# A change to a kernel

A Trainium2 kernel in raw Bass. Each change is traced through the code before it is run; then its result is given, and at the end why.

## The inputs

From the reference program:

~~~python
kernel_name = 'mk_decoder_preln_d2_seqx_r8_e65f01'
~~~

The reference program's inputs, by name, type and shape:

~~~text
x: float32 [16, 128, 128]
ctx_1024: float32 [16, 128, 128]
L0_attn_q_heads: float32 [128, 128]
L0_attn_k_heads: float32 [128, 128]
L0_attn_v_heads: float32 [128, 128]
L0_attn_output_proj: float32 [128, 128]
L0_xattn_Wq: float32 [128, 512]
L0_xattn_Wk: float32 [128, 512]
L0_xattn_Wv: float32 [128, 512]
L0_xattn_Wo: float32 [512, 128]
L0_xattn_bo: float32 [128]
L0_ffn_weight: float32 [128, 128]
L1_attn_Wqkv: float32 [384, 128]
L1_attn_Wout: float32 [128, 128]
L1_xattn_Q: float32 [128, 16, 64]
L1_xattn_K: float32 [128, 16, 64]
L1_xattn_V: float32 [128, 16, 64]
L1_xattn_O: float32 [128, 16, 64]
L1_ffn_gate_w: float32 [128, 8]
L1_ffn_gate_b: float32 [8]
L1_ffn_expert_w: float32 [8, 128, 128]
L1_ffn_expert_b: float32 [8, 128]
~~~

## The kernel

This version passes the check below. Parts that the changes do not touch are left out, as marked.

~~~python
from contextlib import ExitStack
import math
import concourse.bass as bass
from concourse import mybir
F32 = mybir.dt.float32
F32R = mybir.dt.float32r
BF16 = mybir.dt.bfloat16
FP16 = mybir.dt.float16
ALU = mybir.AluOpType
ACT = mybir.ActivationFunctionType
AX_X = mybir.AxisListType.X
P = 128
NSEQ = 16
SH, SD = 16, 8
XD = 64
UNIT = 8
UN = UNIT * P
EXPERTS = 8
# ... lines 19 to 21 left out
Q_MAX = 127.0
MASKED = -1e30
# ... lines 24 to 35 stand in the diff
def since(name, first):
    return name, lambda i: i if i >= first else None
def ago(name, n):
    return name, lambda i: i - n if i >= n else None
def second(name):
    return name, lambda i: i | 1
def second_ago(name, n):
# ... lines 43 to 50 stand in the diff
        add(f"{L}.rs", "POOL", 1272, [source], [f"{L}.nm"])
        add(f"{L}.nm", "ACT", 380, [f"{L}.rs"], [f"{L}.un" if L == "ffn" else f"{L}.xT"])
# ... lines 53 to 57 left out
    def self_attention(L, source, maxima, following, loads, loads_out):
# ... lines 59 to 65 left out
        turns = [f"{L}.ex.{u}" if maxima else f"{L}.bd.{u}" for u in range(2)]
# ... lines 67 to 81 left out
        fill(f"{L}.y", 223, [f"{L}.oTe", loads_out], f"{L}.res")
        add(f"{L}.res", "DVE", 835, [f"{L}.y"], [f"{following}.rs"])
# ... lines 84 to 93 stand in the diff
        norm(L, source, [f"{L}.q.{c}" for c in range(chunks)])
        for c in range(chunks):
            fill(f"{L}.q.{c}", 893, [f"{L}.xTe", loads], f"{L}.qe.{c}", [f"{L}.s1.{c}"])
            add(f"{L}.qe.{c}", "ACT", 487, [f"{L}.q.{c}"])
# ... lines 98 to 104 stand in the diff
            add(f"{L}.wT.{c}", "ACT", 914, [f"{L}.t.{c}"], [f"{L}.pv.{c}"])
            fill(f"{L}.pv.{c}", 873, [f"{L}.wT.{c}", f"{L}.ve.{c}"], f"{L}.oTe.{c}", [f"{L}.y"])
            add(f"{L}.oTe.{c}", "ACT", 486, [f"{L}.pv.{c}"])
        fill(f"{L}.y", 893 * chunks, [f"{L}.oTe.{c}" for c in range(chunks)], f"{L}.res")
        add(f"{L}.res", "DVE", 840, [f"{L}.y", *biased], [f"{following}.rs"])
    for name, cost in (("x0", 3300), ("first", 300), ("x1", 2300), ("c0", 400), ("b_k", 700), ("b_v", 1300),
                       ("masks", 2000), ("more", 3300), ("e_k", 1400), ("e_v", 1500), ("x", 1900), ("ctx", 2400), ("self1", 800), ("cross1", 3900), ("moe", 1300)):
# ... lines 112 to 120 stand in the diff
    self_attention("self0", "self0.st", True, "cross0", "in.first", "in.more")
    add("self0.bi", "POOL", 412, ["self0.res", "in.more"], [ago("cross0.res", 2)])
    cross_attention("cross0", "self0.res", 1, "ffn", ["self0.bi"], "b_k", "b_v", "in.more")
# ... lines 124 to 128 left out
    add("ffn.res", "DVE", 875, ["ffn.y"], ["self1.rs"])
    self_attention("self1", "ffn.res", False, "cross1", "in.self1", "in.self1")
    cross_attention("cross1", "self1.res", 2, "moe", [], "e_k", "e_v", "in.cross1")
# ... lines 132 to 139 stand in the diff
    add("moe.gTe", "ACT", 167, ["moe.gT"])
    add("moe.ml", "DVE", 1150, ["moe.e", "moe.w"])
    add("moe.sm", "POOL", 3293, ["moe.ml"], ["moe.o"])
# ... lines 143 to 145 left out
TAIL = dict(PE=210, DVE=84, ACT=110, POOL=43, SP=0)
HOP = dict(PE=dict(DVE=47, ACT=97, POOL=97, SP=97, PE=0), DVE=dict(PE=155, ACT=35, POOL=80, SP=80, DVE=0),
           ACT=dict(PE=155, DVE=33, POOL=78, SP=78, ACT=0), POOL=dict(PE=215, DVE=33, ACT=34, SP=34, POOL=0),
           SP=dict(PE=100, DVE=100, ACT=100, POOL=100, SP=0))
CODES = "abcdefghijklmnopqrstuvwxyzABCDEFGHIJKLMNOPQRSTUVWXYZ0123456789"
ORDER = dict(
    PE=(
# ... lines 153 to 168 left out
    DVE=(
# ... lines 170 to 195 left out
    POOL=(
# ... lines 197 to 202 left out
    ),
    SP=(
# ... lines 205 to 211 stand in the diff
        return "32 by 32", "32 rows"
    if step in ("s1", "s2"):
        return ("32 rows",) * 2 if L == "self1" else ("64 rows",) * 2
# ... lines 215 to 218 left out
class Plan:
    def __init__(self, steps):
        self.steps = steps
        names, seen = list(steps), dict.fromkeys(steps, 0)
        self.order = {e: [] for e in TAIL}
        for engine, codes in ORDER.items():
            for a, b in zip(codes[::2], codes[1::2]):
                name = names[len(CODES) * CODES.index(a) + CODES.index(b)]
# ... lines 227 to 238 stand in the diff
            i, name = self.order[engine][at[engine]]
            s = steps[name]
            times = [idle[engine]]
            for a, which in s.needs:
# ... lines 243 to 251 stand in the diff
            assert now < math.inf
            engine = list(TAIL)[engine]
            i, name = self.order[engine][at[engine]]
            at[engine] += 1
            s = steps[name]
            cost = s.cost
            if engine == "PE":
                cost += switch(name) * (array_parts(name)[0] != parts)
# ... lines 260 to 274 stand in the diff
        self.nc, self.ctx, self.name = nc, ctx, name
        self.moments = self.sb("moments", [P, 6])
        self.mean_var = self.sb("mean_var", [P, 2])
        self.var_eps = self.sb("var_eps", [P, 1])
        self.minus_mean = self.sb("minus_mean", [P, 1])
        self.rstd = self.sb("rstd", [P, 1])
        self.xn = self.sb("xn", [P, P])
        self.stats_ready = self.sem("stats_ready")
        self.rstd_ready = self.sem("rstd_ready")
        self.xn_ready = self.sem("xn_ready")
    def sb(self, name, shape, dt=F32):
        return self.ctx.enter_context(self.nc.sbuf_tensor(f"{name}_{self.name}", shape, dt))
    def sem(self, name):
        return self.ctx.enter_context(self.nc.semaphore(f"{name}_{self.name}"))
class Attention(Stage):
    def __init__(self, nc, ctx, name, heads, units, width, chunks, maxima):
        Stage.__init__(self, nc, ctx, name)
        sb = self.sb
        self.units, self.width, self.chunks = units, width, chunks
        self.xnT = sb("xnT", [P, P])
        self.w = [sb(f"w{u}", [P, UN]) for u in range(units)]
        self.attnT = sb("attnT", [P, heads * width // P, P])
        if maxima:
            self.row_max = sb("row_max", [P, units, UNIT])
            self.diff = self.w if width == SD else [sb(f"diff{u}", [P, UN]) for u in range(units)]
            self.diff_ready = [self.sem(f"diff_ready{u}") for u in range(units)]
        else:
            self.weighed = [self.sem(f"weighed{u}") for u in range(units)]
class SelfAttention(Attention):
    def __init__(self, nc, ctx, name, maxima):
        Attention.__init__(self, nc, ctx, name, SH, 2, SD, 1, maxima)
        self.v = self.sb("v", [P, SH, 3, SD + 1])
        self.w_low = [self.sb(f"w_low{u}", [P, UN], FP16) for u in range(2)]
        self.low_ready = [self.sem(f"low_ready{u}") for u in range(2)]
        self.v_parts = self.sem("v_parts")
        self.attn = self.sb("attn", [P, P])
        self.plain = self.sb("plain", [P, P])
        self.by_head = self.sb("by_head", [P, 4, P])
        self.o_sum = self.sb("o_sum", [P, SH, SD + 1])
class CrossAttention(Attention):
    def __init__(self, nc, ctx, name, heads):
        Attention.__init__(self, nc, ctx, name, heads, heads // UNIT, XD, heads // UNIT, True)
        self.v = [self.sb(f"v{b}", [P, heads, XD]) for b in range(AHEAD[name])]
        self.kT = [self.sb(f"kT{b}", [P, heads // 2, 2, P]) for b in range(AHEAD[name] // 2)]
        self.qT = self.sb("qT", [P, heads // 2, P])
        self.e = self.diff
        self.e_sum = self.sb("e_sum", [P, self.units, UNIT])
        self.e_rec = self.sb("e_rec", [P, self.units, UNIT])
        self.max_ready = [self.sem(f"max_ready{u}") for u in range(self.units)]
        self.rec_ready = [self.sem(f"rec_ready{u}") for u in range(self.units)]
# ... lines 325 to 331 left out
def decoder(nc, t, out):
    ctx = ExitStack()
    with ctx:
        def sb(name, shape, dt=F32):
            return ctx.enter_context(nc.sbuf_tensor(name, shape, dt))
        def sem(name):
            return ctx.enter_context(nc.semaphore(name))
        def twice(name, shape):
            with nc.sbuf_tensor(name, shape, F32) as loaded_as:
# ... lines 341 to 351 stand in the diff
                filled[key] = len(filled) + 1
            else:
                scored[key] = len(scored) + 1
        def full(i, *names):
            return max(filled[i, n] for n in names)
# ... lines 357 to 371 stand in the diff
        ident_b = sb("ident_b", [P, P], BF16)
        mask = [sb(f"mask{j}", [P, 4, P], BF16) for j in range(4)]
        s_bound = sb("s_bound", [P, P])
# ... lines 375 to 394 left out
        for name, width in (("b_k", 8), ("b_v", 8), ("e_k", 16), ("e_v", 16)):
# ... lines 396 to 407 left out
        moe = Stage(nc, ctx, "moe")
        stages = dict(self0=self0, cross0=cross0, ffn=ffn, self1=self1, cross1=cross1, moe=moe)
        self0.qk_w, self0.v_w, self0.o_w = wt["a_qk"], wt["a_v"], wt["a_o"]
        self1.qk_w, self1.v_w, self1.o_w = wt["d_qk"], wt["d_v"], wt["d_o"]
        cross0.letter, cross1.letter = "b", "e"
        cross0.q_w, cross0.k_w, cross0.v_w, cross0.o_w = (wt[x] for x in ("b_q", "b_k", "b_v", "b_o"))
        cross1.q_w, cross1.k_w, cross1.v_w, cross1.o_w = (wt[x] for x in ("e_q", "e_k", "e_v", "e_o"))
# ... lines 415 to 433 left out
        g_weight = sb("g_weight", [P, P])
        g_weightT = sb("g_weightT", [P, P])
        weighted = sb("weighted", [P, EXPERTS, P])
        mix = sb("mix", [P, P])
        t_unit, t_round = weighted[:, 0, :], weighted[:, 1, :]
        bias_added = sem("bias_added")
        quant_scale = sem("quant_scale")
        units_ready = sem("units_ready")
        gate_in = sem("gate_in")
        gate_exp = sem("gate_exp")
        mixed = sem("mixed")
        stored = sem("stored")
        consts = sem("consts")
        const_b = sem("const_b")
# ... lines 448 to 481 left out
        def run(engine, do_step):
            for i, name in plan.order[engine]:
                if name == "consts":
                    continue
                L, _, rest = name.partition(".")
# ... lines 487 to 508 left out
        def _(pool):
# ... lines 510 to 552 left out
            def cut_v(L, i):
# ... lines 554 to 556 left out
                pool.drain()
                pool.tensor_tensor(L.v[:, :, 2, 0:SD], L.v[:, :, 1, 0:SD], high[:, :, 1, 0:SD], ALU.subtract)\
                    .then_inc(L.v_parts, 1)
            def low(L, i, u):
                if L is self1:
                    pool.wait_ge(L.weighed[u], i + 1)
                else:
                    pool.wait_ge(*taken(i, f"{L.name}.s1", u))
# ... lines 565 to 572 left out
            def mix_experts(i):
                pool.wait_ge(*taken(i, "moe.e"))
# ... lines 575 to 577 left out
                pool.drain()
                pool.tensor_tensor(weighted[:, 0:2, :], weighted[:, 0:2, :], weighted[:, 2:4, :], ALU.add)
                pool.drain()
                pool.tensor_tensor(weighted[:, 0, :], weighted[:, 0, :], weighted[:, 1, :], ALU.add)
                pool.drain()
                pool.tensor_tensor(mix[:], weighted[:, 0, :], x_all[:, i, :], ALU.add).then_inc(mixed, 1)
# ... lines 584 to 601 left out
        def _(act):
            def take(i, name, dst, src, **scale):
                act.wait_ge(x_full, full(i, name))
                act.activation(dst, src, ACT.Copy, **scale).then_inc(emptied(i, name)[0], 1)
            def self_qk(L, i):
                name, at = f"{L.name}.qk", 0 if L is self0 else P
                if i:
                    act.wait_ge(s_full, score(i - 1, f"{L.name}.s1" if L is self0 else f"{L.name}.s2"))
                take(i, name, L.plain[:], bank(i, name)[:, at:at + P])
                for j in range(4):
                    take(i, name, L.by_head[:, j, :], bank(i, name)[:, P - at:2 * P - at],
                         scale=head_mask[:, j:j + 1])
            def four(i, name, dst, **scale):
                take(i, name, dst, bank(i, name)[:].rearrange("p (c n) -> p c n", c=4), **scale)
            def self_exps(L, i, u):
                if L is self1:
                    act.wait_ge(*taken(i, "self1.s2", u))
                    act.activation(L.w[u][:], L.w[u][:], ACT.Exp, scale=SD ** -0.5, bias=shift[:])\
                        .then_inc(L.weighed[u], 1)
                else:
                    if i:
                        act.wait_ge(x_full, full(i - 1, f"{L.name}.pv"))
                    act.wait_ge(s_full, score(i, f"self0.t.{u}"))
                    act.activation(L.w[u][:], group(i, "self0.s1", u)[:], ACT.Exp, scale=SD ** -0.5)\
                        .then_inc(taken(i, "self0.s1", u)[0], 1)
            def cross_exps(L, i, u):
                turn = f"{L.name}.s1.{u}"
                S_ = group(i, turn)
                act.wait_ge(L.max_ready[u], i + 1)
                if i:
                    act.wait_ge(s_full, score(i - 1, f"{L.name}.t.{u}"))
# ... lines 633 to 639 stand in the diff
                    act.wait_ge(x_full, full(i - 1, f"{L.name}.pv.{u}"))
                act.wait_ge(s_full, score(i, turn))
                act.activation(L.w[u][:], group(i, turn)[:], ACT.Copy).then_inc(taken(i, turn)[0], 1)
            def normalise(L, i):
                act.wait_ge(L.rstd_ready, i + 1)
                if i and L is not ffn:
                    act.wait_ge(x_full, full(i - 1, f"{L.name}.xT"))
                act.activation(L.xn[:], x_all[:, i, :], ACT.Identity, bias=L.minus_mean[:], scale=L.rstd[:])\
                    .then_inc(L.xn_ready, 1)
            def in_units(i):
# ... lines 650 to 652 left out
                act.activation(a_unit[:], ffn.xn[:], ACT.Copy, scale=a_rec[:]).then_inc(units_ready, 1)
            def high_copy(name):
                act.wait_ge(loaded[CUT[name]], load_count(CUT[name]))
                act.activation(high_part(name), whole(name), ACT.Copy).then_inc(hi_ready[name], 1)
            def moe_parts(i):
# ... lines 658 to 660 left out
                act.activation(moe_hi[:], xT, ACT.Copy).then_inc(moe_high, 1)
            def do_step(i, name, L, step, u):
# ... lines 663 to 668 left out
                if step == "xTe":
                    fill = f"{L.name}.xT"
# ... lines 671 to 682 left out
                if step == "ve" and L.width == SD:
                    if i:
                        act.wait_ge(x_full, full(i - 1, f"{L.name}.pv"))
                    fill = f"{L.name}.v"
                    take(i, fill, L.v[:, :, 0, 0:SD], bank(i, fill)[:, 0:P].rearrange("p (h w) -> p h w", w=SD))
                if step == "ve" and L.width == XD:
                    ahead = AHEAD[L.name]
                    if i >= ahead:
                        act.wait_ge(x_full, full(i - ahead, f"{L.name}.pv.{u}"))
                    fill = f"{L.name}.v.{u}"
                    take(i, fill, L.v[i % ahead][:, UNIT * u:UNIT * (u + 1), 0:XD],
                         bank(i, fill)[:].rearrange("p (h w) -> p h w", w=XD))
                if step == "ke":
                    ahead = AHEAD[L.name]
                    if i >= ahead:
                        act.wait_ge(s_full, score((i | 1) - ahead, f"{L.name}.s1.{u}"))
                    fill, pair = f"{L.name}.k.{u}", 4 * u + 2 * (i % 2)
                    take(i, fill, L.kT[i // 2 % (ahead // 2)][:, pair:pair + 2, :, :],
                         bank(i, fill)[:].rearrange("p (c s n) -> p c s n", c=2, s=2))
                if step == "qe":
                    if i:
                        act.wait_ge(s_full, score(i - 1, f"{L.name}.s1.{u}"))
                    four(i, f"{L.name}.q.{u}", L.qT[:, 4 * u:4 * u + 4, :],
                         scale=XD ** -0.5 if L is cross0 else 1.0)
# ... lines 707 to 732 left out
        def _(dve):
            def stats(L, i, x):
# ... lines 735 to 737 left out
                dve.drain()
                dve.bn_aggr(L.mean_var[:], L.moments[:]).then_inc(L.stats_ready, 1)
            def quant_scales(i):
                dve.wait_ge(ffn.xn_ready, i + 1)
                dve.tensor_reduce(a_max[:], ffn.xn[:], AX_X, ALU.max, apply_absolute_value=True)
                dve.drain()
                dve.tensor_scalar(a_scale[:], a_max[:], Q_EPS, 1.0 / Q_MAX, ALU.add, ALU.mult)
                dve.drain()
# ... lines 746 to 751 left out
            def round_units(i):
# ... lines 753 to 757 left out
                dve.drain()
                dve.tensor_scalar(a_intT[:], units, ROUND, -ROUND, ALU.add, ALU.add)\
                    .then_inc(emptied(i, "ffn.xT")[0], 1)
            def negative_max(L, i, u):
                turn = f"{L.name}.s1.{u}"
                dve.wait_ge(s_full, score(i, turn))
                dve.tensor_reduce(L.row_max[:, u, :], group(i, turn)[:].rearrange("p (h k) -> p h k", h=UNIT), AX_X,
                                  ALU.max, negate=True).then_inc(L.max_ready[u], 1)
            def reciprocal_sums(L, i, u):
                dve.wait_ge(*taken(i, f"{L.name}.s1.{u}"))
                if i:
                    dve.wait_ge(L.diff_ready[u], i)
                dve.tensor_reduce(L.e_sum[:, u, :], L.e[u][:].rearrange("p (h k) -> p h k", h=UNIT), AX_X, ALU.add)
                dve.drain()
                dve.reciprocal(L.e_rec[:, u, :], L.e_sum[:, u, :]).then_inc(L.rec_ready[u], 1)
            def less_max(L, i, u):
                scores = group(i, f"{L.name}.s1", u)[:].rearrange("p (h k) -> p h k", h=UNIT)
                dve.wait_ge(s_full, score(i, f"{L.name}.s1"))
                if i:
                    dve.wait_ge(s_full, score(i - 1, f"{L.name}.t.{u}"))
                dve.tensor_reduce(L.row_max[:, u, :], scores, AX_X, ALU.max)
                dve.drain()
                dve.tensor_tensor(L.diff[u][:].rearrange("p (h k) -> p h k", h=UNIT), scores,
                                  L.row_max[:, u, :].unsqueeze(2).broadcast_to([P, UNIT, P]), ALU.subtract)\
                    .then_inc(L.diff_ready[u], 1)
            def bound(L, i, u):
                name = f"{L.name}.s2"
                dve.wait_ge(s_full, score(i, name))
                if i:
                    dve.wait_ge(x_full, full(i - 1, f"{L.name}.pv"))
                dve.scalar_tensor_tensor(out=L.w[u][:].rearrange("p (h q) -> p h q", h=UNIT),
                                         in0=group(i, name, u)[:].rearrange("p (h q) -> p h q", h=UNIT),
                                         scalar=-CLIP * SD ** 0.5,
                                         in1=s_bound[:].unsqueeze(1).broadcast_to([P, UNIT, P]),
                                         op0=ALU.max, op1=ALU.min).then_inc(taken(i, name, u)[0], 1)
            def self_attn(L, i):
                name = f"{L.name}.pv"
                o_rec = bank(i, name)[:, SH * 3 * (SD + 1):SH * 3 * (SD + 1) + SH]
                dve.wait_ge(x_full, full(i, name))
# ... lines 797 to 801 left out
                dve.drain()
                dve.reciprocal(o_rec, L.o_sum[:, :, SD])
                dve.drain()
# ... lines 805 to 807 left out
            def residual(L, i):
# ... lines 809 to 819 left out
                dve.drain()
                stats(after(L), i, x)
            def gate_logits(i):
# ... lines 823 to 826 left out
                dve.drain()
                dve.tensor_reduce(g_negmax[:], logits[:], AX_X, ALU.max, negate=True).then_inc(gate_in, 1)
            def gate_weights(i):
                dve.wait_ge(gate_exp, i + 1)
                dve.reciprocal(g_rec[:], g_sum[:])
                dve.drain()
                dve.tensor_scalar(g_soft[:], gates(i, 1), g_rec[:], None, ALU.mult)
                dve.tensor_scalar(gates(i, 2), gates(i, 1), g_rec[:], None, ALU.mult)
                dve.drain()
                dve.scalar_tensor_tensor(out=gates(i, 3), in0=gates(i, 2), scalar=THRESHOLD, in1=g_soft[:],
                                         op0=ALU.is_ge, op1=ALU.mult, accum_out=g_keptsum[:])
                dve.drain()
                dve.tensor_scalar(g_guarded[:], g_keptsum[:], 0.0, g_keptsum[:], ALU.is_equal, ALU.add)
                dve.drain()
                dve.reciprocal(g_rec2[:], g_guarded[:])
                dve.drain()
# ... lines 843 to 846 left out
            def weigh_experts(i):
                dve.wait_ge(s_full, score(i, "moe.e"))
                dve.wait_ge(*emptied(i, "moe.g"))
                if i:
                    dve.wait_ge(mixed, i)
                dve.tensor_tensor(weighted[:], group(i, "moe.e")[:].rearrange("p (e d) -> p e d", e=EXPERTS),
                                  g_weight[:, 0:EXPERTS].unsqueeze(2).broadcast_to([P, EXPERTS, P]), ALU.mult)\
                    .then_inc(taken(i, "moe.e")[0], 1)
            def finish(i):
                dve.wait_ge(x_full, full(i, "moe.b"))
                dve.wait_ge(mixed, i + 1)
                dve.tensor_tensor(x_all[:, i, :], bank(i, "moe.b")[:, 0:P], mix[:], ALU.add)\
# ... lines 859 to 863 left out
            def make_ternary():
# ... lines 865 to 867 left out
                dve.drain()
                dve.reciprocal(t_rec[:], t_scale[:])
                dve.drain()
                dve.tensor_scalar(t_unit, wt["f_w"][:], t_rec[:], ROUND, ALU.mult, ALU.add)
                dve.drain()
                dve.tensor_scalar(t_round, t_unit, -ROUND, 1.0, ALU.add, ALU.min)
                dve.drain()
# ... lines 875 to 917 left out
            dve.tensor_reduce(head_mask[:], head_rows[:].rearrange("p (g j) -> p j g", j=4), AX_X, ALU.max)\
                .then_inc(const_b, 1)
            dve.tensor_copy(ident_b[:], ident[:]).then_inc(const_b, 1)
# ... lines 921 to 933 stand in the diff
                    last = pe.matmul(bank(i, name)[:, P * k:P * (k + 1)], w[:, col:col + P], xT,
                                     start=True, stop=True)
# ... lines 936 to 942 stand in the diff
                    for b in range(4):
                        queries, r = slice(32 * b, 32 * (b + 1)), (b + j) % 4
                        rows = slice(32 * r, 32 * (r + 1))
                        pe.matmul(group(i, name, j // 2)[queries, 512 * (j % 2):512 * (j % 2 + 1)],
                                  ident_b[rows, rows], mask[j][rows, :, :].rearrange("p h k -> p (h k)"),
                                  start=True, stop=False)
# ... lines 949 to 955 stand in the diff
                    for half in range(2):
                        rows = slice(32 * (2 * u + half), 32 * (2 * u + half + 1))
                        last = pe.matmul(group(i, name, u)[:, 512 * half:512 * (half + 1)], L.plain[rows, :],
                                         L.by_head[rows, :, :].rearrange("p j n -> p (j n)"), start=start, stop=True)
                last.then_inc(s_full, 1)
            def cross_scores1(L, i, name, c):
                pe.wait_ge(*emptied(i, f"{L.name}.q.{c}"))
# ... lines 963 to 969 stand in the diff
                    last = pe.matmul(S_[:, at:at + P], L.qT[rows, h // 2, :],
                                     kT[rows, h // 2, i % 2, :],
                                     start=True, stop=True)
                last.then_inc(s_full, 1)
            def turn_over(L, i, name, u):
                if L is self0:
# ... lines 976 to 982 stand in the diff
                last.then_inc(s_full, 1)
            def self_pv(L, i, name):
                W1 = SD + 1
                high = v_halves(L.v).rearrange("p h s w -> p h (s w)")
                pe.wait_ge(L.v_parts, i + 1)
                room(i, name)
                for h in range(SH):
# ... lines 990 to 992 left out
                    at = 3 * W1 * h
                    pe.matmul(bank(i, name)[:, at:at + 3 * W1], halves(L.w[u][:])[:, P * k:P * (k + 1)],
                              high[:, h, :], start=True, stop=False)
                    last = pe.matmul(bank(i, name)[:, at:at + 2 * W1], L.w_low[u][:, P * k:P * (k + 1)],
                                     high[:, h, 0:2 * W1], start=False, stop=True)
                last.then_inc(x_full, 1)
            def cross_pv(L, i, name, c):
                pe.wait_ge(*emptied(i, f"{L.name}.v.{c}"))
                pe.wait_ge(*taken(i, f"{L.name}.t.{c}"))
                room(i, name)
                v = L.v[i % AHEAD[L.name]]
                for h in range(UNIT * c, UNIT * (c + 1)):
                    rows, pair = slice(XD * (h % 2), XD * (h % 2 + 1)), h % UNIT // 2
                    last = pe.matmul(bank(i, name)[rows, P * pair:P * (pair + 1)], v[:, h, :],
                                     L.w[c][:, P * place(h):P * (place(h) + 1)], start=True, stop=True)
                last.then_inc(x_full, 1)
            def two_sequences(L, i, name, c):
                pair, hi = slice(i & ~1, (i & ~1) + 2), high[f"{L.letter}_k"]
                lo, x_hi, x_lo = low[f"{L.letter}_k"], cT_hi[:, pair, :], cT_lo[:, pair, :]
                for m in range(2):
                    at = P * (4 * c + 2 * (i % 2) + m)
                    block, out_ = slice(at, at + P), bank(i, name)[:, 2 * P * m:2 * P * (m + 1)]
                    pe.matmul(out_, lo[:, block], x_hi, start=True, stop=False)
                    pe.matmul(out_, hi[:, block], x_lo, start=False, stop=False)
                    last = pe.matmul(out_, hi[:, block], x_hi, start=False, stop=True)
                last.then_inc(x_full, 1)
            def values(L, i, name, c):
                hi, lo = (w[:, 512 * c:512 * (c + 1)] for w in (high[f"{L.letter}_v"], low[f"{L.letter}_v"]))
                x_hi, x_lo = cT_hi[:, i, :], cT_lo[:, i, :]
                pe.matmul(bank(i, name)[:], x_lo, hi, start=True, stop=False)
                pe.matmul(bank(i, name)[:], x_hi, lo, start=False, stop=False)
                pe.matmul(bank(i, name)[:], x_hi, hi, start=False, stop=True).then_inc(x_full, 1)
            def project(L, i, name, n, w):
                for c in range(0, n, 4):
                    pe.wait_ge(*emptied(i, f"{L.name}.oT" if n == 1 else f"{L.name}.pv.{c // 4}"))
                room(i, name)
                for c in range(n):
                    last = pe.matmul(bank(i, name)[:, 0:P], L.attnT[:, c, :], w(c), start=c == 0, stop=c == n - 1)
                last.then_inc(x_full, 1)
            def self_step(i, name, L, step, u):
                if step == "qk":
# ... lines 1034 to 1038 left out
                    for s in range(2):
                        last = pe.matmul(bank(i, name)[:, P * s:P * (s + 1)], L.qk_w[:, s, :], L.xnT[:],
                                         start=True, stop=True)
                    last.then_inc(x_full, 1)
                if step == "v":
# ... lines 1044 to 1048 left out
                    pe.matmul(bank(i, name)[:, 0:P], L.xnT[:], L.v_w[:], start=True, stop=True).then_inc(x_full, 1)
# ... lines 1050 to 1055 left out
                if step == "oT":
                    pe.wait_ge(*emptied(i, f"{L.name}.pv"))
                    room(i, name)
                    pe.transpose(bank(i, name)[:, 0:P], L.attn[:], ident[:]).then_inc(x_full, 1)
# ... lines 1060 to 1063 left out
            def cross_step(i, name, L, step, u):
                if step in ("k", "v"):
                    if i == 0:
                        pe.wait_ge(lo_ready["ctx0"], 1)
                        pe.wait_ge(lo_ready[f"{L.letter}_{step}"], 1)
                    if i == EARLY:
                        pe.wait_ge(lo_ready["ctx1"], 1)
# ... lines 1071 to 1095 left out
            def moe_step(i, name, step):
                if step == "g":
# ... lines 1098 to 1101 left out
                    pe.matmul(bank(i, name)[:, 0:EXPERTS], moe_xnT[:], wt["m_g"][:], start=True, stop=True)\
                        .then_inc(x_full, 1)
                if step == "e":
# ... lines 1105 to 1111 stand in the diff
                                  for w in (high["m_w"], low["m_w"]))
                        pe.matmul(out_, moe_lo[:], hi, start=True, stop=False)
                        pe.matmul(out_, moe_hi[:], lo, start=False, stop=False)
                        last = pe.matmul(out_, moe_hi[:], hi, start=False, stop=True)
                    last.then_inc(s_full, 1)
                if step == "gT":
                    pe.wait_ge(*emptied(i, "moe.g"))
                    room(i, name)
                    pe.transpose(bank(i, name)[:, 0:P], g_weight[:], ident[:]).then_inc(x_full, 1)
# ... lines 1121 to 1125 left out
            def do_step(i, name, L, step, u):
                if step == "xT":
                    pe.wait_ge(units_ready if L is ffn else L.xn_ready, i + 1)
                    room(i, name)
                    pe.transpose(bank(i, name)[:, 0:P], a_unit[:] if L is ffn else L.xn[:], ident[:]).then_inc(x_full, 1)
# ... lines 1131 to 1147 left out
def kernel(**inputs):
# ... lines 1149 to 1153 left out
    def rows(v):
# ... lines 1155 to 1186 left out
~~~

## The check

Each version is built for the chip and then run in the instruction-level simulator with its race detector on. The run must end, and the outputs must be finite and agree with the reference within bounds. A version can fail by a data race, a semaphore race, a deadlock, NaN or inf, wrong values, a read of memory that it has not written, or a refusal by the build. The simulator fills memory that was never written with NaN and refuses most reads of bytes that still belong to an earlier tile.

## Change 1, to the kernel above

~~~diff
--- before.py
+++ after.py
@@ -24,12 +24,13 @@
 ROUND = 1.5 * 2.0 ** 23
 CLIP = 10.0
 SHIFT = 7 * math.log(2.0)
-X_BANKS, S_GROUPS = 4, 2
+BANKS = 8
 AHEAD = dict(cross0=6, cross1=4)
 EARLY = 4
 class Step:
-    def __init__(self, engine, cost, after, again, bank, until, parts, once):
-        self.engine, self.cost, self.bank, self.parts, self.once = engine, cost, bank, parts, once
+    def __init__(self, engine, cost, after, again, bank, until, parts, once, half):
+        self.engine, self.cost, self.bank, self.parts, self.once, self.half = engine, cost, bank, parts, once, half
+        self.width = 2 if bank == "S" else 1
         self.until = () if until is None else (until,) if isinstance(until, str) else tuple(until)
         self.needs = [since(a, 0) if isinstance(a, str) else a for a in after]
         self.needs += [ago(a, 1) if isinstance(a, str) else a for a in again]
@@ -43,8 +44,8 @@
     return name, lambda i: (i | 1) - n if i >= n else None
 def all_steps():
     steps = {}
-    def add(name, engine, cost, after=(), again=(), bank=None, until=None, parts=1, once=False):
-        steps[name] = Step(engine, cost, after, again, bank, until, parts, once)
+    def add(name, engine, cost, after=(), again=(), bank=None, until=None, parts=1, once=False, half=0):
+        steps[name] = Step(engine, cost, after, again, bank, until, parts, once, half)
     def fill(name, cost, after, until, again=(), parts=1, once=False):
         add(name, "PE", cost, after, again, "X", until, parts, once)
     def norm(L, source, users, read="xTe"):
@@ -84,10 +85,10 @@
     def keys_values(L, chunks, k_w, v_w):
         context = ["ctx0.lo", since("ctx1.lo", EARLY)]
         for c in range(chunks):
-            fill(f"{L}.k.{c}", 660, [*context, f"{k_w}.lo"], f"{L}.ke.{c}", [second_ago(f"{L}.s1.{c}", AHEAD[L])])
+            fill(f"{L}.k.{c}", 710, [*context, f"{k_w}.lo"], f"{L}.ke.{c}", [second_ago(f"{L}.s1.{c}", AHEAD[L])])
             add(f"{L}.ke.{c}", "ACT", 486, [f"{L}.k.{c}"])
         for c in range(chunks):
-            fill(f"{L}.v.{c}", 650, [*context, f"{v_w}.lo"], f"{L}.ve.{c}", [ago(f"{L}.pv.{c}", AHEAD[L])])
+            fill(f"{L}.v.{c}", 695, [*context, f"{v_w}.lo"], f"{L}.ve.{c}", [ago(f"{L}.pv.{c}", AHEAD[L])])
             add(f"{L}.ve.{c}", "ACT", 484, [f"{L}.v.{c}"])
     def cross_attention(L, source, chunks, following, biased, k_w, v_w, loads):
         keys_values(L, chunks, k_w, v_w)
@@ -98,7 +99,7 @@
         for c in range(chunks):
             add(f"{L}.s1.{c}", "PE", 893, [f"{L}.qe.{c}", second(f"{L}.ke.{c}")], [f"{L}.t.{c}"], "S", f"{L}.ex.{c}")
             add(f"{L}.mx.{c}", "DVE", 1130, [f"{L}.s1.{c}"])
-            add(f"{L}.ex.{c}", "ACT", 2060, [f"{L}.mx.{c}"], [f"{L}.t.{c}"])
+            add(f"{L}.ex.{c}", "ACT", 2060, [f"{L}.mx.{c}"], [f"{L}.t.{c}"], half=1030)
             add(f"{L}.rc.{c}", "DVE", 1401, [f"{L}.ex.{c}"])
             add(f"{L}.nz.{c}", "POOL", 1856, [f"{L}.rc.{c}"])
             add(f"{L}.t.{c}", "PE", 874, [f"{L}.nz.{c}"], (), "S", f"{L}.wT.{c}")
@@ -112,9 +113,9 @@
         add(f"in.{name}", "SP", cost, once=True)
     add("consts", "POOL", 4150, once=True)
     for name, load, engine, hi, lo in (("ctx0", "c0", "DVE", 530, 610), ("b_k", "b_k", "DVE", 530, 610),
-                                       ("b_v", "b_v", "DVE", 530, 610), ("e_k", "e_k", "POOL", 960, 1900),
-                                       ("e_v", "e_v", "POOL", 960, 1900), ("ctx1", "ctx", "POOL", 1400, 2800),
-                                       ("m_w", "moe", "POOL", 960, 1900)):
+                                       ("b_v", "b_v", "DVE", 530, 610), ("e_k", "e_k", "POOL", 960, 2390),
+                                       ("e_v", "e_v", "POOL", 960, 2370), ("ctx1", "ctx", "POOL", 1400, 3510),
+                                       ("m_w", "moe", "POOL", 960, 2300)):
         add(f"{name}.hi", "ACT", hi, [f"in.{load}", "consts"], once=True)
         add(f"{name}.lo", engine, lo, [f"{name}.hi"], once=True)
     add("self0.st", "DVE", 440, ["in.x0", "consts", since("in.x1", 1), since("in.x", EARLY)], ["self0.rs"])
@@ -132,8 +133,8 @@
     norm("moe", "cross1.res", ["moe.g", "moe.e"], "xl")
     add("moe.xl", "DVE", 215, ["moe.xTe"])
     fill("moe.g", 124, ["moe.xTe", "in.moe"], "moe.w")
-    add("moe.e", "PE", 1300, ["moe.xl", "m_w.lo"], ["moe.sm"], "S", "moe.ml")
-    add("moe.lg", "DVE", 270, ["moe.g"])
+    add("moe.e", "PE", 1385, ["moe.xl", "m_w.lo"], ["moe.sm"], "S", "moe.ml")
+    add("moe.lg", "DVE", 300, ["moe.g"])
     add("moe.ex", "ACT", 279, ["moe.lg"])
     add("moe.w", "DVE", 1650, ["moe.ex"], ["moe.ml", "moe.gT"])
     fill("moe.gT", 110, ["moe.w"], "moe.gTe", ["moe.b"])
@@ -205,7 +206,6 @@
         "aaabacadaeafagahaiajakalamanao"
     ),
 )
-BANKS = dict(X=X_BANKS, S=S_GROUPS)
 def array_parts(name):
     L, step = name.split(".")[:2]
     if step == "s1" and L == "self0":
@@ -227,12 +227,22 @@
                 self.order[engine].append((seen[name], name))
                 seen[name] += 1
         assert all(n == (1 if steps[name].once else NSEQ) for name, n in seen.items())
-        self.bank, self.turn = {}, {}
+        self.banks, self.before = {}, {}
         at, idle = dict.fromkeys(TAIL, 0), dict.fromkeys(TAIL, 0)
         ended, parts = {}, ""
-        empty = {kind: dict.fromkeys(range(n), 0) for kind, n in BANKS.items()}
-        turns = {kind: [0] * n for kind, n in BANKS.items()}
+        empty, last = [0] * BANKS, [None] * BANKS
         gives = {u: (n, k) for n, s in steps.items() for k, u in enumerate(s.until)}
+        def choose(s, asked):
+            chosen, gone = [], set()
+            for _ in s.until:
+                places = range(BANKS) if s.width == 1 else range(BANKS - 2, -1, -1)
+                places = [p for p in places if not gone & {p, p + s.width - 1}]
+                since, at_ = min(((max([asked] + empty[p:p + s.width]), n) for n, p in enumerate(places)),
+                                 default=(math.inf, 0))
+                p = places[at_] if places else 0
+                gone |= set(range(p, p + s.width))
+                chosen.append((since, list(range(p, p + s.width))))
+            return chosen
         def begin(engine):
             if at[engine] == len(self.order[engine]):
                 return math.inf
@@ -243,9 +253,8 @@
                 if which(i) is not None:
                     key = (0 if steps[a].once else which(i)), a
                     times.append(ended.get(key, math.inf) + HOP[steps[a].engine][engine])
-            if s.until:
-                times.append(sorted(empty[s.bank].values())[len(s.until) - 1])
-            return max(times)
+            asked = max(times)
+            return max([asked] + [since for since, _ in choose(s, asked)])
         left = sum(len(o) for o in self.order.values())
         for _ in range(left):
             now, engine = min((begin(e), n) for n, e in enumerate(TAIL))
@@ -260,15 +269,19 @@
                 parts = array_parts(name)[1]
             idle[engine] = now + cost
             ended[i, name] = now + cost + TAIL[engine]
-            for k in range(len(s.until)):
-                b = min((since, b) for b, since in empty[s.bank].items())[1]
-                empty[s.bank][b] = math.inf
-                self.bank[i, name, k] = b
-                self.turn[i, name, k] = (turns[s.bank][b], turns[s.bank][b] + s.parts)
-                turns[s.bank][b] += s.parts
+            self.before[i, name] = []
+            for k, (_, chosen) in enumerate(choose(s, now)):
+                self.banks[i, name, k] = chosen
+                for b in chosen:
+                    if last[b]:
+                        self.before[i, name].append(last[b])
+                    empty[b] = math.inf
             if name in gives:
                 taken, k = gives[name]
-                empty[steps[taken].bank][self.bank[i, taken, k]] = ended[i, name] + HOP[engine]["PE"]
+                for z, b in enumerate(self.banks[i, taken, k]):
+                    half = s.half and z == 0
+                    empty[b] = now + (s.half if half else cost) + TAIL[engine] + HOP[engine]["PE"]
+                    last[b] = i, name, bool(half)
         self.end = max(ended.values())
 class Stage:
     def __init__(self, nc, ctx, name):
@@ -341,11 +354,9 @@
                 pass
             return loaded_as, sb(f"{name}_lo", shape, F32R)
         plan = Plan(all_steps())
-        X = [ctx.enter_context(nc.psum_tensor(f"X{b}", [P, 512], F32)) for b in range(X_BANKS)]
-        S = [ctx.enter_context(nc.psum_tensor(f"S{g}", [P, UN], F32)) for g in range(S_GROUPS)]
+        psum = ctx.enter_context(nc.psum_tensor("psum", [P, BANKS * 512], F32))
         x_full, s_full = sem("x_full"), sem("s_full")
-        x_free = [sem(f"x_free{b}") for b in range(X_BANKS)]
-        s_free = [sem(f"s_free{g}") for g in range(S_GROUPS)]
+        used_up = {u: sem(f"used_up_{u.replace('.', '_')}") for s in plan.steps.values() for u in s.until}
         filled, scored = {}, {}
         for key in plan.order["PE"]:
             if plan.steps[key[1]].bank == "X":
@@ -357,15 +368,25 @@
         def score(i, *names):
             return max(scored[i, n] for n in names)
         def bank(i, name):
-            return X[plan.bank[i, name, 0]]
+            b = plan.banks[i, name, 0][0]
+            return psum[:, 512 * b:512 * (b + 1)]
         def gates(i, k):
             return bank(i, "moe.g")[:, 2 * EXPERTS * k:2 * EXPERTS * k + EXPERTS]
         def group(i, name, k=0):
-            return S[plan.bank[i, name, k]]
+            b = plan.banks[i, name, k][0]
+            return psum[:, 512 * b:512 * (b + 2)]
+        def use_count(i, user, half=False):
+            s = plan.steps[user]
+            if s.half:
+                return 2 * i + (1 if half else 2)
+            return readers[user] * (i + 1)
+        readers = {u: s.parts for s in plan.steps.values() for u in s.until}
         def emptied(i, name):
-            return x_free[plan.bank[i, name, 0]], plan.turn[i, name, 0][1]
+            user = plan.steps[name].until[0]
+            return used_up[user], use_count(i, user)
         def taken(i, name, k=0):
-            return s_free[plan.bank[i, name, k]], plan.turn[i, name, k][1]
+            user = plan.steps[name].until[k]
+            return used_up[user], use_count(i, user)
         x_all = sb("x_all", [P, NSEQ, P])
         cT_all, cT_lo = twice("cT_all", [P, NSEQ, P])
         ident = sb("ident", [P, P])
@@ -633,7 +654,8 @@
                 for p in range(UNIT):
                     last = act.activation(L.e[u][:, P * p:P * (p + 1)], S_[:, P * p:P * (p + 1)], ACT.Exp,
                                           bias=L.row_max[:, u, p:p + 1])
-                last.then_inc(taken(i, turn)[0], 1)
+                    if p % 4 == 3:
+                        last.then_inc(taken(i, turn)[0], 1)
             def weights_by_key(L, i, u):
                 turn = f"{L.name}.t.{u}"
                 if i:
@@ -921,13 +943,13 @@
             run("DVE", do_step)
         @block.tensor
         def _(pe):
+            waited = {}
             def room(i, name):
-                if plan.turn[i, name, 0][0]:
-                    pe.wait_ge(x_free[plan.bank[i, name, 0]], plan.turn[i, name, 0][0])
-            def room_for_scores(i, name, turns=1):
-                for k in range(turns):
-                    if plan.turn[i, name, k][0]:
-                        pe.wait_ge(s_free[plan.bank[i, name, k]], plan.turn[i, name, k][0])
+                for j, user, half in plan.before[i, name]:
+                    count = use_count(j, user, half)
+                    if waited.get(user, 0) < count:
+                        pe.wait_ge(used_up[user], count)
+                        waited[user] = count
             def four_pairs(i, name, w, c, xT):
                 for k in range(4):
                     col = P * (4 * c + k)
@@ -936,7 +958,7 @@
                 last.then_inc(x_full, 1)
             def self_scores1(L, i, name):
                 pe.wait_ge(*emptied(i, f"{L.name}.qk"))
-                room_for_scores(i, name, 2)
+                room(i, name)
                 if i == 0:
                     pe.wait_ge(masks_turned, 16 * 6)
                 for j in range(4):
@@ -949,7 +971,7 @@
                 quarters(L, i, name, False)
             def self_scores2(L, i, name):
                 pe.wait_ge(*emptied(i, f"{L.name}.qk"))
-                room_for_scores(i, name, 2)
+                room(i, name)
                 quarters(L, i, name, True)
             def quarters(L, i, name, start):
                 for u in range(2):
@@ -963,7 +985,7 @@
                 pe.wait_ge(*emptied(i | 1, f"{L.name}.k.{c}"))
                 if i:
                     pe.wait_ge(L.diff_ready[c], i)
-                room_for_scores(i, name)
+                room(i, name)
                 S_, kT = group(i, name), L.kT[i // 2 % (AHEAD[L.name] // 2)]
                 for h in range(UNIT * c, UNIT * (c + 1)):
                     rows, at = slice(XD * (h % 2), XD * (h % 2 + 1)), P * place(h)
@@ -976,7 +998,7 @@
                     S_ = group(i, f"{L.name}.s1", u)
                 else:
                     S_ = group(i, name)
-                    room_for_scores(i, name)
+                    room(i, name)
                 pe.wait_ge(L.diff_ready[u], i + 1)
                 for k in range(UNIT):
                     last = pe.transpose(S_[:, P * k:P * (k + 1)], L.diff[u][:, P * k:P * (k + 1)], ident[:])
@@ -1105,7 +1127,7 @@
                     if i == 0:
                         pe.wait_ge(lo_ready["m_w"], 1)
                     pe.wait_ge(*emptied(i, "moe.xT"))
-                    room_for_scores(i, name)
+                    room(i, name)
                     for half in range(2):
                         out_ = group(i, name)[:, 512 * half:512 * (half + 1)]
                         hi, lo = (w[:, 4 * half:4 * half + 4, :].rearrange("p e d -> p (e d)")
~~~

### Trace

**Step 1. Hunks in diff order.**
- Constants: `X_BANKS, S_GROUPS` become `BANKS = 8`. `Step` gains `half` and `width` (2 for "S", else 1).
- `add` passes `half`. Costs change for `k`, `v`, the `.lo` steps of `e_k`, `e_v`, `ctx1` and `m_w`, `moe.e` and `moe.lg`. `ex` of the cross layers gets `half=1030`.
- `Plan`: one pool of eight banks, `choose`, `self.banks`, `self.before`, `last`. `turn` is gone. `ORDER` has no hunk.
- `decoder`: one `psum` tensor [128, 4096] replaces X0..X3 and S0, S1. One semaphore `used_up_<user>` per reader step replaces the per-bank ones. `bank`, `group`, `emptied` and `taken` are rewritten, and `use_count` and `readers` are new.
- `cross_exps` increments at p = 3 and p = 7.
- PE: `room` waits on the `before` list with a `waited` memo. `room_for_scores` is removed and its printed calls are replaced.

**Step 2. PSUM space and slices.**
4096 fp32 columns are 16 KiB per partition, which the Trainium skill gives as the whole PSUM. The old tensors held 4·512 + 2·1024 = 4096 columns, so the amount is equal. `psum[:, 512 * b:512 * (b + 1)]` is one bank. A group from b covers b and b+1, and `range(BANKS - 2, -1, -1)` runs 6 to 0, so its last bank is 7.
Matmuls write `512 * half` or `P * k` slices inside a group, each within one 2 KiB bank because b·512 is a bank start. `[:]` and `[:, a:b]` now act on a sliced view instead of a tensor. The code slices views elsewhere, as in `halves(...)[:, ...]`.

**Step 3. `choose` called twice.**
`begin` calls `choose(s, asked)`, and the loop then calls `choose(s, now)` with a later time. Could the second call pick a pair that leaves none for the second user of `self0.s1`?
Say the first call chose A and B, disjoint and both free by `now`. At `now`, every free place ties at `now`, and the lowest n wins, which is the highest p. So F is at or above both A and B. The lower of A and B starts at least two below the higher one, so it is disjoint from F. A free second pair always remains.
Banks in use carry `math.inf` until their reader is placed and a release time after that, which `choose` compares, so none is taken early. When no place exists, the default gives inf and `begin` returns inf.

**Step 4. `before` and `last`.**
A bank becomes finite only in `if name in gives`, which sets `last[b]` in the same loop. So a reused bank names its latest reader, and a first use has `None` and no wait. `self.banks[i, taken, k]` uses the reader's i, which equals the fill's i.
Earlier readers of a bank are covered by the chain: the previous writer waited for them, and the latest reader follows that writer. The memo skips a wait only where PE already waited for at least that count of that semaphore. The counts are monotone and never cleared, so the skip is sound.

**Step 5. Counts by hand.**
For `cross0.s1.0` the user is `cross0.ex.0`. At i=0 p=3 makes the semaphore 1 and p=7 makes it 2. `use_count(0, user, True)` is 1 and the full count is 2. At i=7 they are 15 and 16, and at i=15 they are 31 and 32.
`reciprocal_sums` waits `taken`, which is 2i+2 and so the second increment. For `self0.qk`, `self_qk` issues five takes, and `readers` is `s.parts`, the figure the old `turns` used. The call that gives it is left out.

**Step 6. The half release.**
After p=3, can PE write the first bank while anything still reads it? Activations p = 0..3 read columns 0 to 511, which is exactly bank b. p = 4..7 read 512 to 1023, which is bank b+1. ScalarE is strict FIFO in the skill, and the increment sits on the p=3 activation itself.
DVE's `negative_max` reads both banks, but ACT waits `max_ready[u]` before p=0, so that read is over. PE then writes bank b while ACT reads b+1. The skill's PSUM collision rule concerns one bank and quadrant, so different banks are clear.
`z == 0` marks the first of `[p, p+1]`, which matches. Bank b+1 records the full count.

**Step 7. One semaphore per user: can increments of turn i+1 satisfy a wait for turn i?**
That needs two engines incrementing one `used_up`. Seen incrementers are single: ACT for takes, `ex` and `weights_by_key`, DVE for `bound`, `round_units` and `weigh_experts`. Each runs its turns in order.
The doubtful one is `moe.xT`, read by ACT (`xTe`, `moe_parts`) and by DVE (`xl`). Its increments are partly in left-out lines. If both count, ACT of i+1 could pass DVE of i only if it runs before `moe.e` of i. `norm("moe", ..., ["moe.g", "moe.e"], "xl")` names `moe.e` as a user to await before overwriting, and `moe.e` waits `emptied(i, "moe.xT")`. That closes it by the plan; the ACT wait line itself is not printed.

**Step 8. SBUF orders that old bank waits gave by accident.**
- `row_max` rewritten by `mx(i)`: s1(i) waits `diff_ready[c]` at i, which follows `rc` and thus `ex(i-1)`.
- `L.e` in `ex(i)`: waits `t(i-1)` by `score`.
- `e_sum`, `e_rec`: `dve.wait_ge(L.diff_ready[u], i)`.
- `kT`, `v`, `qT`, `w`: explicit waits on `s1` or `pv`.
- `self0.t` writes the s1 group without `room`. It waits `diff_ready[u]`, and the pair stays held until `self0.ex.u`, which reads after `score(i, "self0.t.u")`.

These stand on their own waits.

**Step 9. Deadlock.**
Every new PE wait names a reader that the plan placed earlier in its sequence, so the real waits follow one topological order. The remaining risk is in the plan itself: free banks without an adjacent pair while their holders need a later PE step, which `assert now < math.inf` would stop.
The old order kept at most four X banks and two groups held. New single fills take the lowest free bank and pairs the highest, which works against splitting. `ORDER` is left out, so this cannot be run by hand.

**Step 10. Semaphore number and names.**
About fifty users replace six semaphores. With the printed ones (18 in `Stage`, about 19 in the attention classes, the rest in `decoder`), the total looks as if it fits. No printed line still uses `x_free`, `s_free`, `plan.turn`, `X[` or `S[`. `readers` is defined before any emission calls `use_count`.

**Step 11. Weighing.**
No printed line gives a fault. The riskiest new access is PE writing the first bank after half of `ex`. It is closed by `if p % 4 == 3` together with `use_count`'s 2i+1 and the `max_ready` wait. What is left is a fragmented bank pool in the plan, or an unseen line. The forecast is that the version passes.

Verdict before the run: it passes the check (chance of passing: 83 in 100).

### Result

The version passed the check.

## Why change 1 passed

A near version was refused by the build:

~~~text
AssertionError: scalar_tensor_tensor: in1 lowers to [[128, 128], [0, 2], [0, 4], [1, 128]], which has 3 free dimensions of more than one element; the compiler back end takes at most two besides the partition dimension (contiguous dimensions merge: slice or rearrange the operand so that they do, or issue one scalar_tensor_tensor per outer index) (the compiler back end: "ScalarTensorTensor instruction requires 2D or 3D inputs")
  line 939, in _: run("DVE", do_step)
  line 499, in run: do_step(i, name, stages.get(L), step, int(u or 0))
  line 918, in do_step: bound(L, i, u)
  line 804, in bound: dve.scalar_tensor_tensor(out=L.w[u][:].rearrange("p (b h q) -> p b h q", b=2, q=P),
~~~

From that version to this one (the hunks that bear on the fault; 13 others are left out):

~~~diff
--- before.py
+++ after.py
@@ -233,4 +233,15 @@
         empty, last = [0] * BANKS, [None] * BANKS
         gives = {u: (n, k) for n, s in steps.items() for k, u in enumerate(s.until)}
+        def choose(s, asked):
+            chosen, gone = [], set()
+            for _ in s.until:
+                places = range(BANKS) if s.width == 1 else range(BANKS - 2, -1, -1)
+                places = [p for p in places if not gone & {p, p + s.width - 1}]
+                since, at_ = min(((max([asked] + empty[p:p + s.width]), n) for n, p in enumerate(places)),
+                                 default=(math.inf, 0))
+                p = places[at_] if places else 0
+                gone |= set(range(p, p + s.width))
+                chosen.append((since, list(range(p, p + s.width))))
+            return chosen
         def begin(engine):
             if at[engine] == len(self.order[engine]):
@@ -261,6 +271,5 @@
             ended[i, name] = now + cost + TAIL[engine]
             self.before[i, name] = []
-            for k in range(len(s.until)):
-                chosen = sorted(sorted(range(BANKS), key=lambda b: (empty[b], b))[:s.width])
+            for k, (_, chosen) in enumerate(choose(s, now)):
                 self.banks[i, name, k] = chosen
                 for b in chosen:
@@ -360,10 +369,11 @@
             return max(scored[i, n] for n in names)
         def bank(i, name):
-            return psum[:, plan.banks[i, name, 0][0], :]
+            b = plan.banks[i, name, 0][0]
+            return psum[:, 512 * b:512 * (b + 1)]
         def gates(i, k):
             return bank(i, "moe.g")[:, 2 * EXPERTS * k:2 * EXPERTS * k + EXPERTS]
         def group(i, name, k=0):
-            a, b = plan.banks[i, name, k]
-            return psum[:, a:b + 1:b - a, :]
+            b = plan.banks[i, name, k][0]
+            return psum[:, 512 * b:512 * (b + 2)]
         def use_count(i, user, half=False):
             s = plan.steps[user]
@@ -802,8 +808,8 @@
                 if i:
                     dve.wait_ge(x_full, full(i - 1, f"{L.name}.pv"))
-                dve.scalar_tensor_tensor(out=L.w[u][:].rearrange("p (b h q) -> p b h q", b=2, q=P),
-                                         in0=group(i, name, u).rearrange("p b (h q) -> p b h q", q=P),
+                dve.scalar_tensor_tensor(out=L.w[u][:].rearrange("p (h q) -> p h q", h=UNIT),
+                                         in0=group(i, name, u)[:].rearrange("p (h q) -> p h q", h=UNIT),
                                          scalar=-CLIP * SD ** 0.5,
-                                         in1=s_bound[:].unsqueeze(1).unsqueeze(1).broadcast_to([P, 2, UNIT // 2, P]),
+                                         in1=s_bound[:].unsqueeze(1).broadcast_to([P, UNIT, P]),
                                          op0=ALU.max, op1=ALU.min).then_inc(taken(i, name, u)[0], 1)
             def self_attn(L, i):
~~~

The easiest place to break was giving two-bank groups any free banks. `group` returns one contiguous run, `psum[:, 512 * b:512 * (b + 2)]`, and `choose` allots only adjacent pairs, so the readers keep their passing shapes. In `bound`, out and in0 are viewed `p h q`, and in1 is `s_bound[:].unsqueeze(1).broadcast_to([P, UNIT, P])`: two free dimensions each.

The near version chose banks with `sorted(sorted(range(BANKS), ...)[:s.width])`, any two, and `group` returned `psum[:, a:b + 1:b - a, :]`. A group then had a bank dimension, and `bound` broadcast to `[P, 2, UNIT // 2, P]`. The build refused in1, `[[128, 128], [0, 2], [0, 4], [1, 128]]`: three free dimensions of more than one element, where the message allows at most two besides the partition dimension for `scalar_tensor_tensor`. That rule comes from the message alone.

Reuse is kept ordered by `room`, which waits for the reader in `plan.before`. The early release of a first bank is exact: `if p % 4 == 3` increments on the p = 3 activation, the last read of columns 0 to 511, and `use_count` gives 2i + 1. The near build stopped in `bound`; later instructions were not run.

The trace in hindsight. The forecast was right. Steps 3, 4 and 6 decided it: pairs stay disjoint, each reused bank names its last reader, and the half release is exact. Recounted: 4·512 + 2·1024 = 4096; counts 15 and 16 at i=7, 31 and 32 at i=15; semaphores 18 and 19. 

Step 2 checked the banks of `group` but not the dimension count of DVE operands, which is what the near version broke. Steps 5 (`parts` of `self0.qk`), 7 (`moe.xT`), 8 (who increments the cross `diff_ready`) and 9 (`ORDER`) rested on left-out lines. The pass settles that the plan finds adjacent pairs and, in the simulator, that the counts agree; nothing about the chip.

To carry over. When a change re-allots PSUM banks to multi-bank groups, check that each group stays contiguous, or count the free dimensions that every reader's operands then need, broadcast ones included: `scalar_tensor_tensor` was refused with three. For each early bank release, match the increment to the last read of that bank.
